# A change to a kernel

A Trainium2 kernel in raw Bass. Each change is traced through the code before it is run; then its result is given, and at the end why.

## The inputs

From the reference program:

~~~python
kernel_name = 'mk_recurrent_d1_jaxref_r8_dd72ae'
_drawn_inputs = setup_inputs
def setup_inputs(seed: int=0):
    np.random.seed(seed)
    _w = jnp.asarray
    def _L0_attn_setup():
        import jax, jax.numpy as jnp
        import numpy as np
        DIM = 512
        N_HEADS = 32
        HEAD_DIM = DIM // N_HEADS
        key = jax.random.key(seed)
        k0, k1, k2, k3, k4 = jax.random.split(key, 5)
        B, T = (2, 256)
        x = jax.random.normal(k0, (B, T, DIM), dtype=jnp.float32)
        s = 1.0 / np.sqrt(DIM)
        wq = jax.random.normal(k1, (DIM, DIM), dtype=jnp.float32) * s
        wk = jax.random.normal(k2, (DIM, HEAD_DIM), dtype=jnp.float32) * s
        wv = jax.random.normal(k3, (DIM, HEAD_DIM), dtype=jnp.float32) * s
        wo = jax.random.normal(k4, (DIM, DIM), dtype=jnp.float32) * s
        return {'x': x, 'wq': wq, 'wk': wk, 'wv': wv, 'wo': wo}
    _L0_attn_in = _L0_attn_setup()
    def _L0_ffn_setup():
        import jax, jax.numpy as jnp
        import numpy as np
        DIM = 512
        HID = 1376
        R = 16
        SCALING = 32.0 / 16.0
        def _lora_linear(x, w, a, b):
            base = jnp.einsum('bsd,od->bso', x, w)
            low = jnp.einsum('bsr,or->bso', jnp.einsum('bsd,rd->bsr', x, a), b)
            return base + low * SCALING
        key = jax.random.key(seed)
        ks = jax.random.split(key, 10)
        s_in = 1.0 / np.sqrt(DIM)
        s_hid = 1.0 / np.sqrt(HID)
        return {'x': jax.random.normal(ks[0], (4, 256, DIM), jnp.float32), 'w1': jax.random.normal(ks[1], (HID, DIM), jnp.float32) * s_in, 'w3': jax.random.normal(ks[2], (HID, DIM), jnp.float32) * s_in, 'w2': jax.random.normal(ks[3], (DIM, HID), jnp.float32) * s_hid, 'lora_A1': jax.random.normal(ks[4], (R, DIM), jnp.float32) * s_in, 'lora_B1': jax.random.normal(ks[5], (HID, R), jnp.float32) * 0.02, 'lora_A3': jax.random.normal(ks[6], (R, DIM), jnp.float32) * s_in, 'lora_B3': jax.random.normal(ks[7], (HID, R), jnp.float32) * 0.02, 'lora_A2': jax.random.normal(ks[8], (R, HID), jnp.float32) * s_hid, 'lora_B2': jax.random.normal(ks[9], (DIM, R), jnp.float32) * 0.02}
    _L0_ffn_in = _L0_ffn_setup()
    _d = {'L0_attn_x': _L0_attn_in['x'], 'L0_attn_wq': _L0_attn_in['wq'], 'L0_attn_wk': _L0_attn_in['wk'], 'L0_attn_wv': _L0_attn_in['wv'], 'L0_attn_wo': _L0_attn_in['wo'], 'L0_ffn_w1': _L0_ffn_in['w1'], 'L0_ffn_w3': _L0_ffn_in['w3'], 'L0_ffn_w2': _L0_ffn_in['w2'], 'L0_ffn_lora_A1': _L0_ffn_in['lora_A1'], 'L0_ffn_lora_B1': _L0_ffn_in['lora_B1'], 'L0_ffn_lora_A3': _L0_ffn_in['lora_A3'], 'L0_ffn_lora_B3': _L0_ffn_in['lora_B3'], 'L0_ffn_lora_A2': _L0_ffn_in['lora_A2'], 'L0_ffn_lora_B2': _L0_ffn_in['lora_B2']}
    _x0 = _d['L0_attn_x']
    _d['L0_attn_x'] = jax.random.normal(jax.random.fold_in(jax.random.key(seed), 1), (4, 256, 512), dtype=_x0.dtype)
    del _x0
    return _d
def setup_inputs(seed=0):
    import zlib
    import numpy as np
    out = dict(_drawn_inputs(seed))
    spreads = {}
    factors = {'L0_ffn_lora_A1': 4.384,
     'L0_ffn_lora_B1': 4.384,
     'L0_ffn_lora_A3': 3.008,
     'L0_ffn_lora_B3': 3.193,
     'L0_ffn_lora_A2': 3.146,
     'L0_ffn_lora_B2': 3.193}
    for name, (base, spread) in spreads.items():
        noise = np.random.default_rng([zlib.crc32(name.encode()), seed]).standard_normal(out[name].shape)
        drawn = base * np.exp(spread * noise) if base else spread * noise
        out[name] = jnp.asarray(drawn.astype(out[name].dtype))
    for name, factor in factors.items():
        out[name] = (out[name] * factor).astype(out[name].dtype)
    return out
~~~

## The kernel

This version passes the check below. Parts that the changes do not touch are left out, as marked.

~~~python
from contextlib import ExitStack
import numpy as np
import concourse.bass as bass
# ... lines 4 to 10 stand in the diff
P = 128
BATCH, SEQ, DIM = 4, 256, 512
TOK = BATCH * SEQ
HALF = TOK // 2
HID, RANK = 1376, 16
HEADS, HDIM = 32, 16
DT = DIM // P
HT = -(-HID // P)
# ... lines 19 to 21 left out
SCORE_SCALE = float(HDIM) ** -0.5
NEG = -1.0e30
UNITS = BATCH * HEADS // 8
RAW_RING = 4
# ... lines 26 to 65 stand in the diff
                if k == 8:
                    steps.append(("q", s // 2 + 1))
            if s >= UNITS - 2 and k == 6:
                steps.append(("ba", "w2", s - UNITS + 2))
    for half in range(2):
        for k in range(HT):
# ... lines 72 to 78 left out
            if half == 0 and k >= HT - 4:
                steps += [("w", "wo", k - HT + 4), ("osplit", 0, k - HT + 4)]
            if half == 1 and 1 <= k < 5:
# ... lines 82 to 97 stand in the diff
    split_no = number(steps, {"w", "ba"})
# ... lines 99 to 104 stand in the diff
        def sem(name):
# ... lines 106 to 131 stand in the diff
        ol = sb("ol", [P, 512])
        rden = sb("rden", [P, 2, 2, 4])
        on = sb("on", [P, 2, P])
# ... lines 135 to 150 stand in the diff
        xhi_ready = sem("xhi_ready")
        xlo_ready = sem("xlo_ready")
        kv_copied = sem("kv_copied")
# ... lines 154 to 156 left out
        max_done = sem("max_done")
# ... lines 158 to 162 left out
        gate_done = sem("gate_done")
        q_hi = sem("q_hi")
        q_lo = sem("q_lo")
        m_ready = sem("m_ready")
        mrow_ready = sem("mrow_ready")
# ... lines 168 to 181 left out
        chain = sem("chain")
        def x_tile(i):
            return g[:, 7 + i // 2, (i % 2) * 512:(i % 2) * 512 + 512]
# ... lines 185 to 190 stand in the diff
                "xt": lambda i: (xlo_ready, i + 1),
                "kv": lambda half: (k_ready, half + 1),
                "vt": lambda half: (v_ready, half + 1),
# ... lines 194 to 200 stand in the diff
                "ot": lambda u: (oT_ready, u + 1),
                "wo": lambda half, d: (s_read, DT * half + d + 1),
            }
            eng.wait_ge(*last_reader[kind](*at))
        def wait_filled(eng, step):
            eng.wait_ge(aux_filled, aux_no[step] + 1)
        def aux(step):
            return bank[AUX0 + aux_no[step] % AUX_RING]
        def split_dst(step, part):
            _, name, i = step
# ... lines 211 to 222 left out
            tile = w13[:, i % 2, 0 if name == "w1" else 1, part, :]
# ... lines 224 to 242 left out
        def g_src(half, k):
            return g[0:hid_rows(k), k, half * HALF:(half + 1) * HALF]
        def o_hi_tile(o):
            return kst[:, o // 2, (o % 2) * 512:(o % 2) * 512 + 512]
        def o_lo_tile(o):
            return qsplit[:, o // 2, o % 2, :]
# ... lines 249 to 259 stand in the diff
                    old = raw_steps[n - RAW_RING]
                    if old[0] == "w":
                        sp.wait_ge(w_lo, split_no[old] + 1)
                    elif old[0] == "ba":
                        sp.wait_ge(merged, merged_no[old] + 1)
                    else:
                        sp.wait_ge(y_ready, old[1] * DT + old[2] + 1)
                kind, name, i = step
                tile = raw[:, n % RAW_RING, :]
                if kind == "fin":
                    half, d = name, i
                    src = xT[d * P:(d + 1) * P, half * HALF:(half + 1) * HALF]
                    dst = tile
                elif name == "wkv":
                    src, dst = wkv, tile[:, 0:DT * KV_ROWS]
                elif name == "wq":
                    src, dst = wq[i], tile
                elif name == "wo":
                    src, dst = wo[i * P:(i + 1) * P, :], tile
                elif name == "w2":
                    src, dst = w2T[i * P:i * P + hid_rows(i), :], tile[0:hid_rows(i)]
                else:
                    main, last = (w1, w1_last) if name == "w1" else (w3, w3_last)
                    if i < HT - 1:
                        src, dst = main[i], tile
                    else:
                        src, dst = last, cut(tile, name, i)
                sp.dma_start(dst, src).then_inc(raw_in[n % RAW_RING], 16)
            def move_queries(k):
                sp.wait_ge(q_lo, k + 1)
                if k >= 2:
                    wait_filled(sp, ("exp", 2 * (k - 2) + 1, 5))
                for blk, part in enumerate((0, 1, 0)):
                    for j in range(4):
# ... lines 294 to 313 stand in the diff
                    sp.dma_start(outT[d * P:(d + 1) * P, half * HALF:(half + 1) * HALF],
                                 y[:, d, :]).then_inc(y_out[d], 16)
            for d in range(DT):
                sp.wait_ge(y_out[d], 32)
        @block.tensor
        def _(pe):
# ... lines 320 to 337 left out
            def kv(step):
# ... lines 339 to 345 left out
                mm.then_inc(aux_filled, 1)
            def vt(step):
                half = step[1]
                ps = take_bank(step)
                pe.wait_ge(kv_copied, half + 1)
                for i in range(4):
                    t0 = half * HALF + i * P
                    mm = pe.transpose(ps[:, i * KV_ROWS:(i + 1) * KV_ROWS], kv_rows[:, t0:t0 + P],
                                      ident[0:KV_ROWS, 0:KV_ROWS])
                mm.then_inc(aux_filled, 1)
            def ba(step):
# ... lines 357 to 370 stand in the diff
                ps = take_bank(step)
                pe.wait_ge(w_lo, split_no[("w", "wq", o)] + 1)
                for c in range(DT):
                    mm = three_passes(ps[:, :], [wq_s[:, o, part, c * P:(c + 1) * P] for part in (0, 1)],
                                      x_parts(c, half), c == 0, c == DT - 1)
                mm.then_inc(aux_filled, 1)
            def ffn1(step):
                _, t, i = step
                half, w, c = i // 8, (i // 4) % 2, i % 4
                m = hid_rows(t)
                if i == 0:
                    pe.wait_ge(w_lo, split_no[("ba", "w1", t)] + 1)
                if i == 4:
                    pe.wait_ge(w_lo, split_no[("ba", "w3", t)] + 1)
                if t == 0 and i % 8 == 0:
                    pe.wait_ge(xlo_ready, 4 * (half + 1))
                if c == 0 and t >= 1:
                    pe.wait_ge(gate_done, 2 * (t - 1) + half + 1)
                ps = bank[2 * half + w]
                mm = three_passes(ps[0:m, :], [w13[:, t % 2, w, part, c * P:c * P + m] for part in (0, 1)],
                                  x_parts(c, half), c == 0, c == DT - 1)
                if c == DT - 1:
                    mm.then_inc(h_ready, 1)
            def causal_scores(step):
                _, u, k = step
                half, o, b2 = unit(u)
                kcol = (2 * half + b2) * SEQ
                st = stack[(u // 2) % 2]
                ps = take_bank(step)
                if k == 0:
# ... lines 401 to 427 stand in the diff
                half, o, b2 = unit(u)
                kcol = (2 * half + b2) * SEQ
# ... lines 430 to 436 stand in the diff
                else:
                    pp, e = (k - 2) // 2, (k - 2) % 2
                    mm = pe.matmul(ps[:, :], kst[0:KROWS, e, kcol:kcol + P],
                                   st[0:KROWS, 2 * pp:2 * pp + 2, b2 * SEQ:(b2 + 1) * SEQ],
                                   start=True, stop=True)
                mm.then_inc(aux_filled, 1)
            def pv(step):
                u = step[1]
                half, o, b2 = unit(u)
                kt = 2 * (2 * half + b2)
                ps = take_bank(step)
# ... lines 448 to 456 left out
                mm.then_inc(aux_filled, 1)
            def olt(step):
# ... lines 459 to 461 left out
                for n in range(4):
                    mm = pe.transpose(ps[:, n * P:(n + 1) * P], ol[:, n * P:(n + 1) * P], ident[:])
                mm.then_inc(aux_filled, 1)
            def ot(step):
                u = step[1]
                ps = take_bank(step)
                pe.wait_ge(on_ready, u + 1)
                for qt in range(2):
                    mm = pe.transpose(ps[:, qt * P:(qt + 1) * P], on[:, qt, :], ident[:])
                mm.then_inc(aux_filled, 1)
# ... lines 472 to 483 stand in the diff
                mm = three_passes(bank[d][:, :], w, [g_entry(half, k, part) for part in (0, 1)],
                                  k == 0, k == HT - 1)
                if k == HT - 1:
                    mm.then_inc(f_ready, 1)
                elif d == DT - 1:
                    mm.then_inc(f_step, 1)
            def out_proj(step):
                _, half, d = step
                ps = take_bank(step)
                if d == 0:
                    pe.wait_ge(o_lo, 4 * (half + 1))
                    pe.wait_ge(w_lo, split_no[("w", "wo", 3)] + 1)
                for o in range(4):
                    mm = three_passes(ps[:, :], [stack[part][:, o, d * P:(d + 1) * P] for part in (0, 1)],
# ... lines 498 to 504 stand in the diff
            for step in steps:
                if step[0] in do:
                    do[step[0]](step)
        @block.scalar
        def _(act):
            def split_weight(step):
# ... lines 511 to 513 left out
                else:
                    n = raw_no[step]
                    act.wait_ge(raw_in[n % RAW_RING], 16 * (n // RAW_RING + 1))
# ... lines 517 to 520 left out
                if name == "w2" and i == 0:
                    wait_filled(act, ("q", UNITS // 2 - 1))
                if name == "w2" and i == 4:
                    act.wait_ge(h_ready, 4 * HT)
# ... lines 525 to 536 stand in the diff
                elif kind == "xt":
                    i = step[1]
                    wait_filled(act, step)
                    nc.scalar.copy(xsplit[:, 0, :, i * P:(i + 1) * P],
                                   aux(step)[:].rearrange("p (c t) -> p c t", c=DT)).then_inc(xhi_ready, 1)
                elif kind == "kv":
                    half = step[1]
                    wait_filled(act, step)
                    nc.scalar.copy(kv_rows[:, half * HALF:(half + 1) * HALF],
                                   aux(step)[0:KV_ROWS, :]).then_inc(kv_copied, 1)
                elif kind == "q":
# ... lines 548 to 551 left out
                    nc.scalar.copy(qsplit[:, k % 2, 0, :], aux(step)[:]).then_inc(q_hi, 1)
                elif kind == "ffn1":
                    _, t, i = step
                    if i % 8 == 3:
                        half = i // 8
                        m = hid_rows(t)
                        act.wait_ge(h_ready, 4 * t + 2 * half + 1)
# ... lines 559 to 570 stand in the diff
                    if k == 0 and u >= 1:
                        wait_filled(act, ("pv", u - 1))
# ... lines 573 to 578 left out
                elif kind == "pv":
# ... lines 580 to 583 left out
                    nc.scalar.copy(ol[:], aux(step)[:]).then_inc(ol_ready, 1)
# ... lines 585 to 603 left out
                elif kind == "osplit":
                    _, half, o = step
                    act.wait_ge(oT_ready, UNITS if half else UNITS // 2)
                    if o == 0:
                        if half == 0:
                            wait_filled(act, ("exp", UNITS - 1, 5))
                        else:
                            wait_filled(act, ("wo", 0, DT - 1))
                    nc.scalar.copy(o_hi_tile(o), oT[:, o, half * HALF:(half + 1) * HALF]).then_inc(o_hi, 1)
                elif kind == "fin":
                    _, half, d = step
# ... lines 615 to 618 left out
                    nc.scalar.activation(u_t[:, d % 2, :], bank[d][:], ACT.Tanh, scale=0.5).then_inc(ftanh, 1)
        @block.vector
        def _(dve):
            links = [0]
            def link(ins):
                links[0] += 1
# ... lines 625 to 664 stand in the diff
                    dve.wait_ge(xhi_ready, i + 1)
                    nc.vector.tensor_tensor(xsplit[:, 1, :, i * P:(i + 1) * P],
                                            aux(step)[:].rearrange("p (c t) -> p c t", c=DT),
                                            xsplit[:, 0, :, i * P:(i + 1) * P].bitcast(F32),
                                            ALU.subtract).then_inc(xlo_ready, 1)
                elif kind == "kv":
                    half = step[1]
# ... lines 672 to 677 stand in the diff
                    link(last)
                    for e in range(2):
                        last = nc.vector.scalar_tensor_tensor(
                            out=kst[64:96, e, cols], in0=aux(step)[64:96, :], scalar=sel[64:96, e:e + 1],
                            in1=kst[64:96, e, cols].bitcast(F32), op0=ALU.mult, op1=ALU.subtract)
                    last.then_inc(k_ready, 1)
# ... lines 684 to 689 stand in the diff
                    ).then_inc(v_ready, 1)
                elif kind == "ba":
                    _, name, i = step
                    n = raw_no[step]
                    wait_filled(dve, step)
                    dve.wait_ge(raw_in[n % RAW_RING], 16 * (n // RAW_RING + 1))
# ... lines 696 to 699 left out
                    rows = hid_rows(i) if name == "w2" else P
# ... lines 701 to 705 left out
                elif kind == "q":
# ... lines 707 to 709 left out
                    nc.vector.tensor_tensor(qsplit[:, k % 2, 1, :], aux(step)[:],
                                            qsplit[:, k % 2, 0, :].bitcast(F32),
                                            ALU.subtract).then_inc(q_lo, 1)
                elif kind == "ffn1":
                    _, t, i = step
                    if i % 8 == 7:
                        half = i // 8
# ... lines 717 to 748 stand in the diff
                    if u >= 1:
                        wait_filled(dve, ("ot", u - 1))
                    v = aux(step)[:].rearrange("p (e a j c) -> p e a j c", e=2, a=2, j=4)
                    link(nc.vector.reciprocal(rden[:], v[:, :, :, :, HDIM]))
                    for qt in range(2):
                        last = nc.vector.tensor_tensor(
# ... lines 755 to 757 left out
                    last.then_inc(on_ready, 1)
                elif kind == "gsplit":
                    _, half, k = step
                    dve.wait_ge(g_hi, half * HT + k + 1)
                    nc.vector.tensor_tensor(g_entry(half, k, 1), g_src(half, k),
                                            g_entry(half, k, 0).bitcast(F32), ALU.subtract).then_inc(g_lo, 1)
                elif kind == "fin":
# ... lines 765 to 771 left out
                    ins.then_inc(f_read, 1)
# ... lines 773 to 776 left out
                    ins = nc.vector.scalar_tensor_tensor(out=y[:, d, :], in0=gate, scalar=0.5,
                                                         in1=aux(("wo", half, d))[:], op0=ALU.mult, op1=ALU.mult)
                    ins.then_inc(s_read, 1)
                    dve.wait_ge(s_read, n + 1)
                    dve.wait_ge(raw_in[r % RAW_RING], 16 * (r // RAW_RING + 1))
                    nc.vector.tensor_tensor(y[:, d, :], y[:, d, :], raw[:, r % RAW_RING, :],
# ... lines 783 to 790 stand in the diff
                                            split_dst(step, 0).bitcast(F32), ALU.subtract).then_inc(w_lo, 1)
                elif kind == "exp" and step[2] % 2 == 1:
                    _, u, k = step
# ... lines 794 to 807 left out
def kernel(L0_attn_x, L0_attn_wq, L0_attn_wk, L0_attn_wv, L0_attn_wo, L0_ffn_w1, L0_ffn_w3, L0_ffn_w2,
# ... lines 809 to 813 left out
    def tiles(w):
# ... lines 815 to 817 left out
        last = wt[:, n * P:].reshape(DT, P, -1).transpose(1, 0, 2)
        return whole, last
    w1, w1_last = tiles(L0_ffn_w1)
    w3, w3_last = tiles(L0_ffn_w3)
# ... lines 822 to 833 stand in the diff
        "A1": L0_ffn_lora_A1, "A3": L0_ffn_lora_A3, "B2T": np.asarray(L0_ffn_lora_B2).T,
        "B1T": np.asarray(L0_ffn_lora_B1).T, "B3T": np.asarray(L0_ffn_lora_B3).T, "A2": L0_ffn_lora_A2,
        "consts": consts,
    }
    arrays = {f"in_{k}": np.ascontiguousarray(v) for k, v in arrays.items()}
    nc = bacc.Bacc("TRN2", target_bir_lowering=False, num_devices=1)
# ... lines 840 to 846 stand in the diff
~~~

## The check

Each version is built for the chip and then run in the instruction-level simulator with its race detector on. The run must end, and the outputs must be finite and agree with the reference within bounds. A version can fail by a data race, a semaphore race, a deadlock, NaN or inf, wrong values, a read of memory that it has not written, or a refusal by the build. The simulator fills memory that was never written with NaN and refuses most reads of bytes that still belong to an earlier tile.

## Change 1, to the kernel above

~~~diff
--- before.py
+++ after.py
@@ -4,7 +4,6 @@
 from concourse import mybir
 F32 = mybir.dt.float32
 F32R = mybir.dt.float32r
-BF16 = mybir.dt.bfloat16
 ALU = mybir.AluOpType
 ACT = mybir.ActivationFunctionType
 AX = mybir.AxisListType
@@ -26,40 +25,41 @@
 AUX0, AUX_RING = 4, 4
 KV_ROWS = 6 * HDIM + HDIM
 Q_DMAS = 12
+M_DMAS = 4
+LROWS = 3 * RANK
 KROWS = 100
+LEAD = 14
 def hid_rows(t):
     return P if t < HT - 1 else HLAST
 def unit(u):
     return u // 8, (u % 8) // 2, u % 2
 def plan():
-    steps = [("ln", 0), ("w", "wkv", 0), ("w", "wq", 0)]
-    steps += [("xt", i) for i in range(4)]
-    steps += [("ln", 1), ("kv", 0)]
-    steps += [("xt", i) for i in range(4, 8)]
-    steps += [("ba", "w1", 0), ("ba", "w3", 0), ("q", 0), ("kv", 1), ("vt", 0), ("vt", 1)]
-    atoms = [("ffn1", t, i) for t in range(HT) for i in range(16)]
-    per_slot = 10
-    at = 0
+    steps = [("ln", 0), ("ln", 1), ("w", "wkv", 0), ("xt", 0), ("xt", 1), ("w", "wq", 0), ("ln", 2),
+             ("xt", 2), ("xt", 3), ("ln", 3), ("kv", 0), ("q", 0), ("xt", 4), ("xt", 5),
+             ("ba", "w1", 0), ("xt", 6), ("xt", 7), ("ba", "w3", 0), ("kv", 1), ("vt", 0), ("vt", 1)]
+    def hidden(n):
+        t, i = n // 16, n % 16
+        ahead = {3: "w1", 7: "w3"}.get(i) if t + 1 < HT else None
+        return [("ffn1", t, i)] + ([("ba", ahead, t + 1)] if ahead else [])
+    for n in range(LEAD):
+        steps += hidden(n)
+    per_slot = -(-(16 * HT - LEAD) // (UNITS + 2))
+    at = LEAD
     for s in range(UNITS + 2):
         for k in range(per_slot):
-            if at < len(atoms):
-                _, t, i = atoms[at]
-                steps.append(atoms[at])
+            if at < 16 * HT:
+                steps += hidden(at)
                 at += 1
-                if t + 1 < HT and i == 3:
-                    steps.append(("ba", "w1", t + 1))
-                if t + 1 < HT and i == 7:
-                    steps.append(("ba", "w3", t + 1))
             a, b, c = s, s - 1, s - 2
             if 0 <= c < UNITS:
                 steps += {0: [("pv", c)], 3: [("olt", c)], 5: [("ot", c)]}.get(k, [])
             if a < UNITS:
                 steps += {0: [("max", a, 0)], 1: [("max", a, 1)], 3: [("max", a, 2)],
-                          4: [("max", a, 3)], 6: [("max", a, 4)], 7: [("max", a, 5)],
-                          9: [("mrow", a, 0), ("mrow", a, 1)]}.get(k, [])
+                          4: [("max", a, 3)], 5: [("max", a, 4)], 6: [("max", a, 5)],
+                          8: [("mrow", a)]}.get(k, [])
             if 0 <= b < UNITS:
-                steps += {2: [("exp", b, 0)], 4: [("exp", b, 1)], 5: [("exp", b, 2)],
-                          6: [("exp", b, 3)], 7: [("exp", b, 4)], 8: [("exp", b, 5)]}.get(k, [])
+                steps += {2: [("exp", b, 0)], 3: [("exp", b, 1)], 4: [("exp", b, 2)],
+                          5: [("exp", b, 3)], 6: [("exp", b, 4)], 7: [("exp", b, 5)]}.get(k, [])
             if s % 2 == 0 and s // 2 + 1 < UNITS // 2:
                 if k == 2 and s // 2 + 1 < 4:
                     steps.append(("w", "wq", s // 2 + 1))
@@ -82,16 +82,26 @@
                 steps.append(("osplit", 1, k - 1))
             if half == 1 and 5 <= k < 9:
                 steps.append(("wo", 1, k - 5))
-            steps += [("ffn2", half, k, d) for d in range(DT)]
+            if half == 0 and k == 0:
+                steps += [("ffn2", 0, 0, 0), ("ffn2", 0, 0, 1)]
+            elif half == 0 and k == 1:
+                steps += [("ffn2", 0, 1, 0), ("ffn2", 0, 1, 1), ("ffn2", 0, 0, 2), ("ffn2", 0, 0, 3),
+                          ("ffn2", 0, 1, 2), ("ffn2", 0, 1, 3)]
+            elif half == 0 or k < HT - 4:
+                steps += [("ffn2", half, k, d) for d in range(DT)]
+            elif k == HT - 1:
+                for d in range(DT):
+                    steps += [("ffn2", 1, kk, d) for kk in range(HT - 4, HT)]
+                    steps.append(("fin", 1, d))
         if half == 0:
             steps += [("wo", 0, d) for d in range(DT)]
-        steps += [("fin", half, d) for d in range(DT)]
+            steps += [("fin", 0, d) for d in range(DT)]
     return steps
 AUX_JOBS = {"xt", "kv", "vt", "ba", "q", "max", "mrow", "exp", "pv", "olt", "ot", "wo"}
 def number(steps, kinds):
     return {s: n for n, s in enumerate(s for s in steps if s[0] in kinds)}
 def mixed_block_kernel(nc, x, xT, wq, wkv, wo, w1, w1_last, w3, w3_last, w2T,
-                       lora_a, lora_b, consts, outT):
+                       first_in, second_in, consts, outT):
     steps = plan()
     aux_no = number(steps, AUX_JOBS)
     aux_steps = list(aux_no)
@@ -99,6 +109,7 @@
     merged_no = number(steps, {"ba"})
     raw_steps = [s for s in steps if s[0] in ("w", "ba", "fin")]
     raw_no = {s: n for n, s in enumerate(raw_steps)}
+    lora_at = {("kv", 0): 0, ("xt", 4): 1, ("ffn1", 0, 0): 2}
     with ExitStack() as ctx:
         def sb(name, shape, dt=F32):
             return ctx.enter_context(nc.sbuf_tensor(name, shape, dt))
@@ -106,26 +117,27 @@
             return ctx.enter_context(nc.semaphore(name))
         bank = [ctx.enter_context(nc.psum_tensor(f"bank{i}", [P, 512], F32)) for i in range(8)]
         ident = sb("ident", [P, P])
-        ident_b = sb("ident_b", [P, P], BF16)
-        mask_f = sb("mask_f", [P, P])
-        mask_b = sb("mask_b", [P, 4, P], BF16)
+        mask = sb("mask", [P, 2 * P])
+        junk = sb("junk", [P, 2 * P])
         sel = sb("sel", [P, 2])
-        lora1 = sb("lora1", [P, HID])
-        lora2 = sb("lora2", [P, DIM])
+        lora_b = sb("lora_b", [P, HID], F32R)
+        lora_a = sb("lora_a", [P, DIM], F32R)
+        lora_a2 = sb("lora_a2", [LROWS, HID], F32R)
+        lora_b2 = sb("lora_b2", [LROWS, DIM], F32R)
         raw = sb("raw", [P, RAW_RING, 512])
         weff = sb("weff", [P, 2, 512])
         xsplit = sb("xsplit", [P, 2, DT, TOK], F32R)
         wq_s = sb("wq_s", [P, 4, 2, 512], F32R)
-        wkv_s = sb("wkv_s", [P, 2, DT, KV_ROWS], F32R)
         w13 = sb("w13", [P, 2, 2, 2, 512], F32R)
         g = sb("g", [P, HT, TOK])
         u_t = sb("u_t", [P, 2, 512])
-        g1 = sb("g1", [P, 512])
         qsplit = sb("qsplit", [P, 2, 2, 512], F32R)
         stack = [sb(f"stack{i}", [P, 4, 512], F32R) for i in range(2)]
+        wkv_s = stack[1][:, 0:2, 0:DT * KV_ROWS].rearrange("p s (c m) -> p s c m", c=DT)
         kst = sb("kst", [P, 2, TOK], F32R)
         vext = sb("vext", [P, 8, 32])
-        negmax = sb("negmax", [P, 2, 4, 2])
+        rowmax = sb("rowmax", [P, 2, 4, 2])
+        mrow = sb("mrow", [16, SEQ])
         msplit = sb("msplit", [P, 2, 4, 4], F32R)
         p0 = sb("p0", [P, 2, 2, 2, SEQ])
         p1 = sb("p1", [P, 2, 4, P])
@@ -135,16 +147,23 @@
         oT = sb("oT", [P, 4, TOK])
         stats = sb("stats", [P, 8, 6])
         mv = sb("mv", [P, 8, 2])
-        lnv = sb("lnv", [P, 5, 8])
+        lnv = sb("lnv", [P, 6, 8])
+        warm = sb("warm", [P, 2])
         y = p0[:].rearrange("p a e b q -> p (a e b q)").rearrange("p (n t) -> p n t", n=4)
         const_in = sem("const_in")
-        lora_in = sem("lora_in")
-        x_in = [sem(f"x_in{h}") for h in range(2)]
+        lora_in = [sem(f"lora_in{r}") for r in range(3)]
+        x_in = [sem(f"x_in{h}") for h in range(4)]
         raw_in = [sem(f"raw_in{i}") for i in range(RAW_RING)]
         q_moved = [sem(f"q_moved{i}") for i in range(2)]
         y_out = [sem(f"y_out{i}") for i in range(4)]
         aux_filled = sem("aux_filled")
-        consts_ready = sem("consts_ready")
+        k_ones = sem("k_ones")
+        v_ones = sem("v_ones")
+        warm_ready = sem("warm_ready")
+        lora_hi = sem("lora_hi")
+        lora_lo = sem("lora_lo")
+        lora_ready = sem("lora_ready")
+        m_moved = sem("m_moved")
         var_ready = sem("var_ready")
         std_ready = sem("std_ready")
         xn_ready = sem("xn_ready")
@@ -185,6 +204,14 @@
         def xn_tile(i):
             return g[:, 3 + i // 2, (i % 2) * 512:(i % 2) * 512 + 512]
         kv_rows = g[0:KV_ROWS, 2, :]
+        g_flat = g[:].rearrange("p t n -> p (t n)")
+        p0_flat = p0[:].rearrange("p a e b q -> p (a e b q)")
+        lora_first = [(lora_a[0:LROWS, :], g_flat[0:LROWS, HID:HID + DIM], 0),
+                      (lora_a[64:64 + LROWS, :], g_flat[64:64 + LROWS, HID:HID + DIM], 1),
+                      (lora_a2[:], p0_flat[0:LROWS, 0:HID], 2)]
+        lora_second = [(lora_b[0:LROWS, :], g_flat[0:LROWS, 0:HID], 0),
+                       (lora_b[64:64 + LROWS, :], g_flat[64:64 + LROWS, 0:HID], 1),
+                       (lora_b2[:], p0_flat[0:LROWS, HID:HID + DIM], 2)]
         def wait_read(eng, step):
             kind, *at = step
             last_reader = {
@@ -194,7 +221,7 @@
                 "ba": lambda name, i: (merged, merged_no[step] + 1),
                 "q": lambda k: (q_lo, k + 1),
                 "max": lambda u, k: (max_done, 6 * u + k + 1),
-                "mrow": lambda u, qt: (mrow_ready, 2 * u + qt + 1),
+                "mrow": lambda u: (mrow_ready, u + 1),
                 "exp": lambda u, k: (exp_done, 6 * u + k + 1),
                 "pv": lambda u: (ol_ready, u + 1),
                 "olt": lambda u: (on_ready, u + 1),
@@ -249,11 +276,14 @@
         block = ctx.enter_context(nc.Block())
         @block.sync
         def _(sp):
-            for i in range(4):
-                sp.dma_start(x_tile(i), x[i * P:(i + 1) * P, :]).then_inc(x_in[0], 16)
+            def load_x(h):
+                for i in (2 * h, 2 * h + 1):
+                    sp.dma_start(x_tile(i), x[i * P:(i + 1) * P, :]).then_inc(x_in[h], 16)
+            load_x(0)
             sp.dma_start(ident[:], consts[:, 0:P]).then_inc(const_in, 16)
-            sp.dma_start(mask_f[:], consts[:, P:2 * P]).then_inc(const_in, 16)
-            sp.dma_start(sel[:], consts[:, 2 * P:2 * P + 2]).then_inc(const_in, 16)
+            sp.dma_start(mask[:], consts[:, P:3 * P]).then_inc(const_in, 16)
+            sp.dma_start(sel[:], consts[:, 3 * P:3 * P + 2]).then_inc(const_in, 16)
+            load_x(1)
             def load_raw(step):
                 n = raw_no[step]
                 if n >= RAW_RING:
@@ -294,20 +324,34 @@
                         sp.dma_start(stack[k % 2][32 * blk:32 * blk + 32, j, :].bitcast(F32),
                                      qsplit[32 * j:32 * j + 32, k % 2, part, :].bitcast(F32)
                                      ).then_inc(q_moved[k % 2], 16)
-            for n in range(2):
-                load_raw(raw_steps[n])
-            for i in range(4, 8):
-                sp.dma_start(x_tile(i), x[i * P:(i + 1) * P, :]).then_inc(x_in[1], 16)
-            for r in range(3):
-                sp.dma_start(lora1[32 * r:32 * r + RANK, :], lora_b[r]).then_inc(lora_in, 16)
-                sp.dma_start(lora2[32 * r:32 * r + RANK, :], lora_a[r]).then_inc(lora_in, 16)
-            for n in range(2, RAW_RING):
-                load_raw(raw_steps[n])
+            def move_maxima(u):
+                b2 = u % 2
+                sp.wait_ge(mrow_ready, u + 1)
+                for j in range(4):
+                    sp.dma_start(stack[(u // 2) % 2][96:100, j, b2 * SEQ:(b2 + 1) * SEQ].bitcast(F32),
+                                 mrow[4 * j:4 * j + 4, :]).then_inc(m_moved, 16)
+            def load_lora(r):
+                for factors, came in ((lora_second, second_in), (lora_first, first_in)):
+                    dst = factors[r][1]
+                    for n in range(3):
+                        rows = slice(n * RANK, (n + 1) * RANK)
+                        sp.dma_start(dst[rows, :], came[r]).then_inc(lora_in[r], 16)
+            load_raw(raw_steps[0])
+            load_x(2)
+            load_raw(raw_steps[1])
+            load_lora(0)
+            load_x(3)
+            load_raw(raw_steps[2])
+            load_lora(1)
+            load_raw(raw_steps[3])
+            load_lora(2)
             for step in steps:
                 if step in raw_no and raw_no[step] + RAW_RING < len(raw_steps):
                     load_raw(raw_steps[raw_no[step] + RAW_RING])
                 if step[0] == "q":
                     move_queries(step[1])
+                if step[0] == "mrow":
+                    move_maxima(step[1])
                 if step[0] == "fin":
                     _, half, d = step
                     sp.wait_ge(y_ready, half * DT + d + 1)
@@ -357,14 +401,16 @@
                 _, name, i = step
                 ps = take_bank(step)
                 m = hid_rows(i)
+                r = {"w1": 0, "w3": 1, "w2": 2}[name]
+                first, second = lora_first[r][0], lora_second[r][0]
+                if i == 0:
+                    pe.wait_ge(lora_ready, r + 1)
                 if name == "w2":
-                    mm = pe.matmul(ps[0:m, :], lora1[64:64 + RANK, i * P:i * P + m],
-                                   lora2[64:64 + RANK, :], start=True, stop=True)
+                    mm = pe.matmul(ps[0:m, :], first[:, i * P:i * P + m], second, start=True, stop=True)
                 else:
-                    r = 0 if name == "w1" else 32
                     for c in range(DT):
-                        mm = pe.matmul(ps[:, c * P:c * P + m], lora2[r:r + RANK, c * P:(c + 1) * P],
-                                       lora1[r:r + RANK, i * P:i * P + m], start=True, stop=True)
+                        mm = pe.matmul(ps[:, c * P:c * P + m], first[:, c * P:(c + 1) * P],
+                                       second[:, i * P:i * P + m], start=True, stop=True)
                 mm.then_inc(aux_filled, 1)
             def q(step):
                 half, o, _ = unit(2 * step[1])
@@ -401,27 +447,22 @@
                     pe.wait_ge(q_moved[(u // 2) % 2], 16 * Q_DMAS * (u // 4 + 1))
                     if u == 0:
                         pe.wait_ge(k_ready, 2)
-                        pe.wait_ge(consts_ready, 1)
                 if k < 4:
-                    pe.matmul(ps[:, :], st[0:96, k, b2 * SEQ + P:b2 * SEQ + 2 * P],
-                              kst[0:96, :, kcol:kcol + SEQ], start=True, stop=False)
-                    mm = pe.matmul(ps[:].rearrange("p (e k) -> p e k", e=2)[:, :, P:2 * P], ident_b[:],
-                                   mask_b[:, 0:2, :], start=False, stop=True)
+                    mm = pe.matmul(ps[:, :], st[0:96, k, b2 * SEQ + P:b2 * SEQ + 2 * P],
+                                   kst[0:96, :, kcol:kcol + SEQ], start=True, stop=True)
                 else:
                     for n in range(2):
-                        pe.matmul(ps[:, 256 * n:256 * n + 256],
-                                  st[0:96, 2 * (k - 4) + n, b2 * SEQ:b2 * SEQ + P],
-                                  kst[0:96, :, kcol:kcol + P], start=(n == 0), stop=False,
-                                  skip_group_check=True)
-                    mm = pe.matmul(ps[:, :], ident_b[:], mask_b[:], start=False, stop=True,
-                                   skip_group_check=True)
+                        mm = pe.matmul(ps[:, 256 * n:256 * n + 256],
+                                       st[0:96, 2 * (k - 4) + n, b2 * SEQ:b2 * SEQ + P],
+                                       kst[0:96, :, kcol:kcol + P], start=True, stop=True)
                 mm.then_inc(aux_filled, 1)
             def max_rows(step):
-                _, u, qt = step
+                u = step[1]
                 ps = take_bank(step)
                 pe.wait_ge(m_ready, u + 1)
-                for j in range(4):
-                    mm = pe.transpose(ps[0:4, j * P:(j + 1) * P], msplit[:, qt, j, :].bitcast(F32), ident[:])
+                for qt in range(2):
+                    mm = pe.transpose(ps[0:16, qt * P:(qt + 1) * P],
+                                      msplit[:, qt].rearrange("p j r -> p (j r)").bitcast(F32), ident[:])
                 mm.then_inc(aux_filled, 1)
             def shifted_scores(step):
                 _, u, k = step
@@ -430,7 +471,9 @@
                 st = stack[(u // 2) % 2]
                 ps = take_bank(step)
                 if k == 0:
-                    pe.wait_ge(mrow_ready, 2 * (u + 1))
+                    pe.wait_ge(m_moved, 16 * M_DMAS * (u + 1))
+                    if u == 0:
+                        pe.wait_ge(k_ones, 3)
                 if k < 2:
                     mm = pe.matmul(ps[:, :], kst[0:KROWS, k, kcol + P:kcol + 2 * P],
                                    st[0:KROWS, :, b2 * SEQ + P:b2 * SEQ + 2 * P], start=True, stop=True)
@@ -472,12 +515,12 @@
             def ffn2(step):
                 _, half, k, d = step
                 m = hid_rows(k)
+                if half == 0 and k == 0 and d % 2 == 0:
+                    pe.wait_ge(gate_done, 2 * HT - 1 + d // 2)
                 if d == 0:
                     pe.wait_ge(g_lo, half * HT + k + 1)
                     if half == 0:
                         pe.wait_ge(w_lo, split_no[("ba", "w2", k)] + 1)
-                        if k == 0:
-                            pe.wait_ge(gate_done, 2 * HT)
                 if k == 0 and half == 1:
                     pe.wait_ge(f_read, d + 1)
                 w = [split_dst(("ba", "w2", k), part)[:, d * P:(d + 1) * P] for part in (0, 1)]
@@ -498,7 +541,6 @@
                                       [o_hi_tile(o), o_lo_tile(o)], o == 0, o == 3)
                 mm.then_inc(aux_filled, 1)
             pe.wait_ge(const_in, 48)
-            pe.wait_ge(lora_in, 96)
             do = {"xt": xt, "kv": kv, "vt": vt, "ba": ba, "q": q, "ffn1": ffn1, "max": causal_scores,
                   "mrow": max_rows, "exp": shifted_scores, "pv": pv, "olt": olt, "ot": ot,
                   "ffn2": ffn2, "wo": out_proj}
@@ -525,12 +567,22 @@
                 if name == "wo" and i == 0:
                     wait_filled(act, ("exp", UNITS - 1, 5))
                 nc.scalar.copy(split_dst(step, 0), split_src(step)).then_inc(w_hi, 1)
+            def split_lora(r):
+                act.wait_ge(lora_in[r], 96)
+                nc.scalar.copy(lora_second[r][0], lora_second[r][1]).then_inc(lora_hi, 1)
+                nc.scalar.copy(lora_first[r][0], lora_first[r][1]).then_inc(lora_hi, 1)
+                act.wait_ge(lora_lo, 2 * r + 2)
+                nc.scalar.copy(lora_second[r][0][0:RANK], lora_second[r][1][0:RANK]).then_inc(lora_ready, 1)
+            act.wait_ge(warm_ready, 1)
+            nc.scalar.activation(warm[:, 1:2], warm[:, 0:1], ACT.Sqrt)
             for step in steps:
                 kind = step[0]
+                if step in lora_at:
+                    split_lora(lora_at[step])
                 if kind == "ln":
-                    act.wait_ge(var_ready, step[1] + 1)
                     h = step[1]
-                    nc.scalar.activation(lnv[:, 1, 4 * h:4 * h + 4], lnv[:, 0, 4 * h:4 * h + 4],
+                    act.wait_ge(var_ready, h + 1)
+                    nc.scalar.activation(lnv[:, 1, 2 * h:2 * h + 2], lnv[:, 0, 2 * h:2 * h + 2],
                                          ACT.Sqrt).then_inc(std_ready, 1)
                 elif kind in ("w", "ba"):
                     split_weight(step)
@@ -559,12 +611,11 @@
                         nc.scalar.activation(u_t[0:m, half, :], bank[2 * half][0:m, :], ACT.Tanh,
                                              scale=0.5).then_inc(tanh_done, 1)
                 elif kind == "mrow":
-                    _, u, qt = step
-                    b2 = u % 2
+                    u = step[1]
                     wait_filled(act, step)
-                    nc.scalar.copy(stack[(u // 2) % 2][96:100, :, b2 * SEQ + qt * P:b2 * SEQ + (qt + 1) * P],
-                                   aux(step)[0:4, :].rearrange("p (j t) -> p j t", j=4)
-                                   ).then_inc(mrow_ready, 1)
+                    if u >= 1:
+                        act.wait_ge(m_moved, 16 * M_DMAS * u)
+                    nc.scalar.copy(mrow[:], aux(step)[0:16, 0:SEQ]).then_inc(mrow_ready, 1)
                 elif kind == "exp":
                     _, u, k = step
                     wait_filled(act, step)
@@ -625,40 +676,31 @@
                 ins.then_inc(chain, 1)
                 dve.wait_ge(chain, links[0])
             def layernorm(h):
-                dve.wait_ge(x_in[h], 64)
-                cols = slice(4 * h, 4 * h + 4)
-                for i in range(4 * h, 4 * h + 4):
-                    link(nc.vector.bn_stats(stats[:, i, :], x_tile(i)))
-                    link(nc.vector.bn_aggr(mv[:, i, :], stats[:, i, :]))
+                dve.wait_ge(x_in[h], 32)
+                two = range(2 * h, 2 * h + 2)
+                cols = slice(2 * h, 2 * h + 2)
+                for i in two:
+                    last = nc.vector.bn_stats(stats[:, i, :], x_tile(i))
+                link(last)
+                for i in two:
+                    last = nc.vector.bn_aggr(mv[:, i, :], stats[:, i, :])
+                link(last)
                 nc.vector.tensor_scalar(lnv[:, 0, cols], mv[:, cols, 1], LN_EPS, None,
                                         ALU.add).then_inc(var_ready, 1)
                 dve.wait_ge(std_ready, h + 1)
                 link(nc.vector.reciprocal(lnv[:, 2, cols], lnv[:, 1, cols]))
-                link(nc.vector.tensor_tensor(lnv[:, 3, cols], lnv[:, 2, cols], lnv[:, 2, cols], ALU.mult))
-                link(nc.vector.tensor_tensor(lnv[:, 3, cols], lnv[:, 3, cols], lnv[:, 0, cols], ALU.mult))
-                link(nc.vector.tensor_scalar(lnv[:, 3, cols], lnv[:, 3, cols], -0.5, 1.5, ALU.mult, ALU.add))
-                link(nc.vector.tensor_tensor(lnv[:, 4, cols], lnv[:, 2, cols], lnv[:, 3, cols], ALU.mult))
-                for i in range(4 * h, 4 * h + 4):
-                    nc.vector.tensor_scalar(xn_tile(i), x_tile(i), mv[:, i, 0:1], lnv[:, 4, i:i + 1],
+                link(nc.vector.scalar_tensor_tensor(out=lnv[:, 3, cols], in0=lnv[:, 2, cols], scalar=-0.5,
+                                                    in1=lnv[:, 2, cols], op0=ALU.mult, op1=ALU.mult))
+                link(nc.vector.tensor_tensor(lnv[:, 4, cols], lnv[:, 3, cols], lnv[:, 0, cols], ALU.mult))
+                link(nc.vector.scalar_tensor_tensor(out=lnv[:, 5, cols], in0=lnv[:, 4, cols], scalar=1.5,
+                                                    in1=lnv[:, 2, cols], op0=ALU.add, op1=ALU.mult))
+                for i in two:
+                    nc.vector.tensor_scalar(xn_tile(i), x_tile(i), mv[:, i, 0:1], lnv[:, 5, i:i + 1],
                                             ALU.subtract, ALU.mult).then_inc(xn_ready, 1)
-            def constants():
-                dve.wait_ge(const_in, 48)
-                nc.vector.tensor_copy(ident_b[:], ident[:])
-                for n in range(4):
-                    nc.vector.tensor_copy(mask_b[:, n, :], mask_f[:])
-                link(nc.vector.memset(kst[96:P, :, :].bitcast(F32), 1.0))
-                for e in range(2):
-                    last = nc.vector.tensor_scalar(kst[96:P, e, :], kst[96:P, e, :].bitcast(F32),
-                                                   sel[96:P, e:e + 1], None, ALU.mult)
-                link(last)
-                link(nc.vector.memset(vext[:], 0.0))
-                nc.vector.memset(vext[:, :, HDIM:HDIM + 1], 1.0).then_inc(consts_ready, 1)
             for step in steps:
                 kind = step[0]
                 if kind == "ln":
                     layernorm(step[1])
-                    if step[1] == 0:
-                        constants()
                 elif kind == "xt":
                     i = step[1]
                     wait_filled(dve, step)
@@ -672,6 +714,8 @@
                     cols = slice(half * HALF, (half + 1) * HALF)
                     wait_filled(dve, step)
                     dve.wait_ge(kv_copied, half + 1)
+                    if half == 0:
+                        dve.wait_ge(const_in, 48)
                     for e in range(2):
                         last = nc.vector.tensor_scalar(kst[0:96, e, cols], aux(step)[0:96, :],
                                                        sel[0:96, e:e + 1], None, ALU.mult)
@@ -684,6 +728,7 @@
                 elif kind == "vt":
                     half = step[1]
                     wait_filled(dve, step)
+                    dve.wait_ge(v_ones, 2)
                     nc.vector.tensor_copy(
                         vext[:, 4 * half:4 * half + 4, 0:HDIM],
                         aux(step)[:, 0:4 * KV_ROWS].rearrange("p (i r) -> p i r", i=4)[:, :, 96:KV_ROWS]
@@ -717,32 +762,36 @@
                         m = hid_rows(t)
                         dve.wait_ge(tanh_done, 2 * t + half + 1)
                         link(nc.vector.scalar_tensor_tensor(
-                            out=g1[0:m], in0=u_t[0:m, half, :], scalar=1.0, in1=bank[2 * half][0:m, :],
+                            out=u_t[0:m, half, :], in0=u_t[0:m, half, :], scalar=1.0, in1=bank[2 * half][0:m, :],
                             op0=ALU.add, op1=ALU.mult))
                         dve.wait_ge(h_ready, 4 * t + 2 * half + 2)
                         nc.vector.scalar_tensor_tensor(
-                            out=g_src(half, t), in0=g1[0:m], scalar=0.5, in1=bank[2 * half + 1][0:m, :],
+                            out=g_src(half, t), in0=u_t[0:m, half, :], scalar=0.5, in1=bank[2 * half + 1][0:m, :],
                             op0=ALU.mult, op1=ALU.mult).then_inc(gate_done, 1)
                 elif kind == "max":
                     _, u, k = step
                     wait_filled(dve, step)
                     if k < 4:
-                        out = negmax[:, 1, k, :]
-                        src = aux(step)[:].rearrange("p (h k) -> p h k", h=2)
+                        heads = [(aux(step)[:, e * SEQ:(e + 1) * SEQ], mask[:], rowmax[:, 1, k, e:e + 1])
+                                 for e in range(2)]
                     else:
-                        out = negmax[:, 0, 2 * (k - 4):2 * (k - 4) + 2, :].rearrange("p j e -> p (j e)")
-                        src = aux(step)[:].rearrange("p (h k) -> p h k", h=4)
-                    ins = nc.vector.tensor_reduce(out, src, AX.X, ALU.max, negate=True)
-                    ins.then_inc(max_done, 1)
+                        heads = [(aux(step)[:, n * P:(n + 1) * P], mask[:, P:2 * P],
+                                  rowmax[:, 0, 2 * (k - 4) + n // 2, n % 2:n % 2 + 1]) for n in range(4)]
+                    for scores, m, out in heads:
+                        last = nc.vector.tensor_tensor_reduce(
+                            out=junk[:, 0:scores.shape[1]], in0=scores, in1=m, scale=1.0, scalar=-3.0e38,
+                            op0=ALU.add, op1=ALU.max, accum_out=out)
+                    last.then_inc(max_done, 1)
                     if k == 5:
                         dve.wait_ge(max_done, 6 * u + 6)
                         if u >= 1:
-                            wait_filled(dve, ("mrow", u - 1, 1))
-                        nm = negmax[:].rearrange("p a j e -> p (a j) e")
+                            wait_filled(dve, ("mrow", u - 1))
+                        rm = rowmax[:].rearrange("p a j e -> p (a j) e")
                         ms = msplit[:].rearrange("p a j e -> p (a j) e")
-                        link(nc.vector.tensor_copy(ms[:, :, 0:2], nm))
-                        nc.vector.tensor_tensor(ms[:, :, 2:4], nm, ms[:, :, 0:2].bitcast(F32),
-                                                ALU.subtract).then_inc(m_ready, 1)
+                        link(nc.vector.tensor_scalar(ms[:, :, 0:2], rm, -1.0, None, ALU.mult))
+                        nc.vector.scalar_tensor_tensor(
+                            out=ms[:, :, 2:4], in0=rm, scalar=-1.0, in1=ms[:, :, 0:2].bitcast(F32),
+                            op0=ALU.mult, op1=ALU.subtract).then_inc(m_ready, 1)
                 elif kind == "olt":
                     u = step[1]
                     wait_filled(dve, step)
@@ -783,8 +832,28 @@
                                             ALU.add).then_inc(y_ready, 1)
         @block.gpsimd
         def _(pool):
+            def lora_rows(r):
+                first, first_raw, _ = lora_first[r]
+                second, second_raw, _ = lora_second[r]
+                pool.wait_ge(lora_hi, 2 * r + 2)
+                nc.gpsimd.tensor_tensor(second[0:32], second_raw[0:32], second[0:32].bitcast(F32),
+                                        ALU.subtract).then_inc(lora_lo, 1)
+                nc.gpsimd.tensor_tensor(first[32:LROWS], first_raw[32:LROWS], first[32:LROWS].bitcast(F32),
+                                        ALU.subtract).then_inc(lora_lo, 1)
+            nc.gpsimd.memset(warm[:], 1.0).then_inc(warm_ready, 1)
+            nc.gpsimd.memset(kst[96:P, :, :].bitcast(F32), 1.0).then_inc(k_ones, 1)
+            nc.gpsimd.memset(vext[:], 0.0).then_inc(v_ones, 1)
+            pool.wait_ge(v_ones, 1)
+            nc.gpsimd.memset(vext[:, :, HDIM:HDIM + 1], 1.0).then_inc(v_ones, 1)
+            pool.wait_ge(const_in, 48)
+            pool.wait_ge(k_ones, 1)
+            for e in range(2):
+                nc.gpsimd.tensor_scalar(kst[96:P, e, :], kst[96:P, e, :].bitcast(F32), sel[96:P, e:e + 1],
+                                        None, ALU.mult).then_inc(k_ones, 1)
             for step in steps:
                 kind = step[0]
+                if step in lora_at:
+                    lora_rows(lora_at[step])
                 if kind in ("w", "ba"):
                     pool.wait_ge(w_hi, split_no[step] + 1)
                     nc.gpsimd.tensor_tensor(split_dst(step, 1), split_src(step),
@@ -822,12 +891,12 @@
     wq, _ = tiles(np.asarray(L0_attn_wq).T)
     wkv = np.concatenate([np.asarray(L0_attn_wk)] * 6 + [np.asarray(L0_attn_wv)], axis=1)
     wkv = wkv.reshape(DT, P, KV_ROWS).transpose(1, 0, 2).reshape(P, DT * KV_ROWS)
-    consts = np.zeros((P, 2 * P + 2), np.float32)
+    consts = np.zeros((P, 3 * P + 2), np.float32)
     consts[:, 0:P] = np.eye(P)
-    consts[:, P:2 * P] = np.where(np.arange(P)[None, :] > np.arange(P)[:, None], NEG, 0.0)
+    consts[:, 2 * P:3 * P] = np.where(np.arange(P)[None, :] > np.arange(P)[:, None], NEG, 0.0)
     for e in range(2):
-        consts[0:96, 2 * P + e] = (np.arange(96) // HDIM) % 2 == e
-        consts[96:100, 2 * P + e] = np.arange(4) % 2 == e
+        consts[0:96, 3 * P + e] = (np.arange(96) // HDIM) % 2 == e
+        consts[96:100, 3 * P + e] = np.arange(4) % 2 == e
     arrays = {
         "x": x, "xT": x.T, "wq": wq, "wkv": wkv, "wo": L0_attn_wo, "w1": w1, "w1_last": w1_last,
         "w3": w3, "w3_last": w3_last, "w2T": np.asarray(L0_ffn_w2).T,
@@ -840,7 +909,7 @@
     ap = {k[3:]: nc.dram_tensor(k, v.shape, F32, kind="ExternalInput").ap() for k, v in arrays.items()}
     outT = nc.dram_tensor("outT", (DIM, TOK), F32, kind="ExternalOutput").ap()
     mixed_block_kernel(nc, ap["x"], ap["xT"], ap["wq"], ap["wkv"], ap["wo"], ap["w1"], ap["w1_last"],
-                       ap["w3"], ap["w3_last"], ap["w2T"], [ap["A1"], ap["A3"], ap["B2T"]],
-                       [ap["B1T"], ap["B3T"], ap["A2"]], ap["consts"], outT)
+                       ap["w3"], ap["w3_last"], ap["w2T"], [ap["A1"], ap["A3"], ap["A2"]],
+                       [ap["B1T"], ap["B3T"], ap["B2T"]], ap["consts"], outT)
     r = run_bass_kernel_spmd(nc, [arrays], core_ids=[0])
     return np.ascontiguousarray(r.results[0]["outT"].T).reshape(BATCH, SEQ, DIM)
~~~

### Trace

1. Hunks in order.
- `BF16`, `ident_b`, `mask_b`, `g1`, `negmax` and `consts_ready` go; `M_DMAS`, `LROWS`=48 and `LEAD` come.
- `plan()`: four `ln` steps, one `mrow` per unit, `max`/`exp` slots moved, `ffn2`/`fin` reordered.
- New buffers: `mask`, `junk`, four F32R LoRA tiles, `rowmax`, `mrow`, `warm`; `wkv_s` now lies in `stack[1]`.
- LoRA factors are staged raw in `g_flat` and `p0_flat`.
- SP: `load_x`, `load_lora`, `move_maxima`.
- PE: `ba` waits on `lora_ready`; the mask matmuls go; `exp` waits on `m_moved` and `k_ones`; `ffn2` splits the `gate_done` wait.
- ACT: `split_lora`, warm Sqrt, copy into `mrow`.
- DVE: shorter layernorm, in-place gate on `u_t`, `tensor_tensor_reduce` into `junk`.
- Pool: constants, `lora_rows`.
- Host: wider `consts`, `A2` and `B2T` swapped.

2. Plan. HT=11, UNITS=16, `per_slot` = ceil(162/18) = 9, so k runs 0 to 8 and `k == 8` still issues `q`. Order per slot s: pv(s-2), max0, max1, exp0, olt, max2, exp1, max3, exp2, ot, max4, exp3, max5, exp4, exp5, mrow(s). `aux_no` follows this list, so the ring of four banks stays consistent.

3. LoRA semaphores. `load_lora(r)` issues 2×3 DMAs, 96 in all, matching `act.wait_ge(lora_in[r], 96)`; `x_in[h]` gets 2×16 = 32. ACT's two copies raise `lora_hi` to 2r+2, Pool's two subtracts raise `lora_lo` to 2r+2, ACT waits for that and raises `lora_ready` to r+1. Does ACT's first visit stall in a cycle? At `("kv", 0)` it waits on Pool, which before that runs `w wkv` and `w wq`, needing only `w_hi` 1 and 2, both issued earlier by ACT. `ba w1 0` on PE follows `kv 0`; `ba w3 0` follows `xt 4`; `ba w2` follows `ffn1 0 0`. No cycle forms.

4. LoRA values. `second` rows 0:16 end as hi (recopied), 16:32 as lo, 32:48 as hi; `first` rows 0:32 are hi, 32:48 lo. The 48-row contraction gives hi·hi + hi·lo + lo·hi. Pool operands start at 0, 32, 64 or 96, with both inputs on the same start partition. For w2, `first` is `lora_a2` (48×1376, from A2) and `second` is `lora_b2` (48×512, from B2T), agreeing with the host swap.

5. Staging overlap. Columns 0:1888 of `g_flat` are `g` tiles 0 and 1; `kv_rows` is tile 2. The first gate write to tile 0 follows `h_ready`, which follows `w_lo` of `ba w3 0`, `aux_filled`, `lora_ready` 2 and `lora_lo` 4, so the raw reads are complete. For `p0`: ACT's last raw read increments `lora_ready` to 3; PE waits for 3 only at `ba w2 0`, in slot 14. The first `exp` write to `p0` comes in slot 1 on ACT. The ACT `exp` lines are left out. A chain exists through ACT's later `mrow` copy for u=0, `mrow_ready`, SP, `m_moved` 64, PE `exp 0 0` and `aux_filled`; ScalarE's queue is FIFO, so this reuse looks covered.

6. `wkv_s` in `stack[1]`. The first overwrite is `move_queries(1)`, after `q_lo` 2, which follows PE's `q 1`. `kv 1` is earlier on PE, and the Trainium skill, page "PSUM — Partial Sum Buffer", states that matmuls complete in program order. That chain orders the overwrite.

7. `move_maxima`. Transposing `msplit[:, qt]` gives row 4j+r, so `mrow[4*j:4*j+4]` lands in rows 96:100 of head slot j, 256 columns wide. Can increments of two units mix on `m_moved`? The DMAs of unit u wait on `mrow_ready` u+1, and ACT gives that only after `act.wait_ge(m_moved, 16 * M_DMAS * u)`. For u=1 that is 64, for u=15 it is 960; all earlier DMAs have landed. PE waits 64(u+1), and unit u+1's DMAs start only once that value is reached, so any value at or above it implies unit u is complete. Rows 96:100 for unit u were last read by `exp(u-4)`, far earlier on PE than `mrow(u)`. No deadlock on SP: `mrow(s)` precedes `q` at k=8, and `exp(s, 0)` comes in slot s+1.

8. The `max` step on DVE. For k<4 the loop issues two instructions, for k≥4 four:
`out=junk[:, 0:scores.shape[1]], ... accum_out=out`, then only `last.then_inc(max_done, 1)`.
For u=0, k=0: e=0 writes `junk[:, 0:256]`, and e=1 writes `junk[:, 0:256]` again. Is anything between them? The loop holds no `link`, no increment and no wait. For k=4 four writes hit `junk[:, 0:128]` back to back. Across steps, `wait_filled` waits on PE's `aux_filled` only, and `dve.wait_ge(max_done, 6 * u + 6)` occurs only after k=5. The removed `tensor_reduce` calls wrote disjoint slices of `negmax` and had no such overlap. The Trainium skill, page "VectorE: DVE Perf Modes", says the drain after an op is no visibility fence and that an instruction that is not held can start before the earlier one has finished. Is e=1 held? Its PSUM input, SBUF input and output all start in quadrant 0, as for e=0, and the scalars are immediates, so by that model it is not. Two writes to the same bytes stand with nothing ordering their completion. `junk` is never read, so values are unharmed, but it is an unordered write-after-write on every schedule. This kernel itself spaces same-engine rewrites with semaphores, as in `pool.wait_ge(v_ones, 1)` between two memsets.

9. Max values. `mask` is zeros then the causal triangle, matching keys 0:128 and 128:256 for query tile 1; `mask[:, P:2*P]` serves tile 0. One tensor input comes from PSUM, which is legal. `start=True` on both halves of a bank is harmless since nothing accumulates. `ms` gets −max as hi, then −max − hi as lo.

10. In-place gate. `u_t[0:m, half]` is now written by DVE and read by its second op, which increments `gate_done`. The next tanh for that half waits `h_ready`, and PE waits `gate_done` ≥ 2(t−1)+half+1 at c==0 first, which closes it. The `fin` tanh into `u_t` follows `ffn2`, which waits `gate_done` 21 for d=0 and 22 for d=2; its own waits are left out.

11. `ffn2` order. Banks 0 and 1 are freed at 21, banks 2 and 3 at 22. `ffn2 0 0 1` follows d=0 on PE. `f_step` fires at d=3 for k=0 then k=1, in order; in half 1 the last group raises `f_step` for kk=7, 8, 9 only at d=3, after `fin 1 0` to `fin 1 2`. The waiters on `f_step` and `g_entry` are left out, so a late hang or overwrite there is not decided.

12. Constants. `k_ones` reaches 3 after the memset and two multiplies; PE waits for it at u=0. `v_ones` 2 guards `vt`. `const_in` 48 is awaited by DVE at `kv 0`, before any `mask` read. `warm` is read at column 0 and written at column 1 after `warm_ready`. Space: the LoRA tiles add about 7.5 KiB and `junk` and `mrow` 1 KiB each, while `wkv_s` (3.5 KiB), `g1` (2 KiB) and the bf16 constants go; growth is about 3 KiB.

13. Weighing. The repeated write to `junk` in step 8 is certain, met at the first `max` step in slot 0. A build refusal over space or over the new reduce would come earlier but is only possible; the `ffn2` tail is later and undecided. The remaining doubt is whether the detector flags a write-after-write on one engine. The forecast is a data race on `junk`.

Verdict before the run: it fails with a data race (chance of passing: 36 in 100).

### Result

The version failed with a data race.

~~~text
RaceCondition: Serialization hazard (Pool instruction with Q7 core 6 writing SBUF partitions 96-111 then Pool instruction with Q7 core 0 writing SBUF partitions 96-111): the earlier instruction is Pool instruction #5 and engine Pool is only synchronized with Pool instructions through #4 when the current instruction issues; two Q7 cores both reading, or both writing, the same 16 SBUF partitions at the same time can corrupt data and hang the Pool engine (seen on trn2 hardware). Make the Pool engine wait for the earlier instruction's completion before it issues the current one.
Earlier instruction:
I-4245 :  PL Memset out=[dt.float32@warm_set:[[2, 128], [1, 2]]] mode=Const constant=1065353216  update:S[warm_ready]++1
Current instruction:
I-4246 :  PL Memset out=[dt.float32@kst_set+196608:[[2048, 32], [1, 2048]]] mode=Const constant=1065353216  update:S[k_ones]++1
~~~

## Trying a fix

The message names two Pool memsets. The earlier, #5, fills `warm` from partition 0, so core 6 writes 96-111; the current one fills `kst[96:P]` from 96, so core 0 writes 96-111. Only instructions through #4 are known complete. The fault was set off by the added constant code on Pool, which follows the `warm` memset with the `kst` one and no wait. The slip recurs: that memset to `vext[:]`, the second `vext` memset to the `kst` multiplies, and those to the first weight split. `lora_rows` repeats it: `first[32:LROWS]` starts at 32 or 96, and `second[0:32]` for r=1 at 64, beside splits that likely start at 0. Each change of start partition needs a Pool wait on completion; existing semaphores supply it without moving rows.

~~~diff
--- before.py
+++ after.py
@@ -842,17 +842,22 @@
                                         ALU.subtract).then_inc(lora_lo, 1)
             nc.gpsimd.memset(warm[:], 1.0).then_inc(warm_ready, 1)
+            pool.wait_ge(warm_ready, 1)
             nc.gpsimd.memset(kst[96:P, :, :].bitcast(F32), 1.0).then_inc(k_ones, 1)
+            pool.wait_ge(k_ones, 1)
             nc.gpsimd.memset(vext[:], 0.0).then_inc(v_ones, 1)
             pool.wait_ge(v_ones, 1)
             nc.gpsimd.memset(vext[:, :, HDIM:HDIM + 1], 1.0).then_inc(v_ones, 1)
             pool.wait_ge(const_in, 48)
-            pool.wait_ge(k_ones, 1)
+            pool.wait_ge(v_ones, 2)
             for e in range(2):
                 nc.gpsimd.tensor_scalar(kst[96:P, e, :], kst[96:P, e, :].bitcast(F32), sel[96:P, e:e + 1],
                                         None, ALU.mult).then_inc(k_ones, 1)
+            pool.wait_ge(k_ones, 3)
             for step in steps:
                 kind = step[0]
                 if step in lora_at:
+                    pool.wait_ge(w_lo, sum(s in split_no for s in steps[:steps.index(step)]))
                     lora_rows(lora_at[step])
+                    pool.wait_ge(lora_lo, 2 * lora_at[step] + 2)
                 if kind in ("w", "ba"):
                     pool.wait_ge(w_hi, split_no[step] + 1)
~~~

Every printed change of start partition on Pool now has a completion wait. The `w_lo` counts come to 2, 2 and 4, all raised by earlier Pool splits, and `lora_lo` is 2, 4 and 6, so no wait depends on a later instruction. No storage is added. The hidden risks are the repeated `junk` writes of step 8, which this run did not reach a ruling on, and the left-out `f_step` waiters. A pass is somewhat more likely than not. Chance of passing: 58 in 100.

The patched version failed with a data race.

~~~text
RaceCondition: Single-core race (core 0)
WRITE(junk) without proper synchronization with prior op WRITE(junk) which is DVE instruction #70, but this WRITE is only synchronized with DVE instructions through #67.
Prior Instruction I-3364 : DVE TENSOR_TENSOR_REDUCE_ADD_MAX wait:S[aux_filled]>=18 out=[dt.float32@junk_set:[[256, 128], [1, 256]], dt.float32@rowmax_set+8:[[16, 128], [1, 1]]] in=[dt.float32@bank5_set:[[512, 128], [1, 256]], dt.float32@mask_set:[[256, 128], [1, 256]], -300000000000000000000000000000000000000, 1] isa_opcode=174 verify=True op_name=TENSOR_TENSOR_REDUCE_ADD_MAX rd1_en=True subdim=0 shape=CustomDveShape.TTSS imm2=0.0 row=1 perf_max=0 stateful=False 
[cut]
~~~

### A second try, on top of the first

The first fault is gone: the run passes the Pool hazard and reaches the write that step 8 predicted. The prior instruction, DVE #70, waits for `aux_filled` 18 and reads bank5. Seventeen aux steps precede `("max", 0, 0)`, so its index is 17 and its bank 4 + 17 % 4 = 5; the output at `rowmax` element 8 is e=0. The next instruction, likely e=1, writes the same 256 columns of `junk`, with DVE known complete only through #67. The message is cut there. The fault was set off by `out=junk[:, 0:scores.shape[1]]` in a loop without `link`. Later steps repeat it, since `max_done` is awaited only after k=5. This repair puts a wait between rewrites inside a step and at each step with k above 0; separate slices would still be reused.

~~~diff
--- before.py
+++ after.py
@@ -778,8 +778,12 @@
                         heads = [(aux(step)[:, n * P:(n + 1) * P], mask[:, P:2 * P],
                                   rowmax[:, 0, 2 * (k - 4) + n // 2, n % 2:n % 2 + 1]) for n in range(4)]
-                    for scores, m, out in heads:
+                    if k:
+                        dve.wait_ge(max_done, 6 * u + k)
+                    for n, (scores, m, out) in enumerate(heads):
                         last = nc.vector.tensor_tensor_reduce(
                             out=junk[:, 0:scores.shape[1]], in0=scores, in1=m, scale=1.0, scalar=-3.0e38,
                             op0=ALU.add, op1=ALU.max, accum_out=out)
+                        if n < len(heads) - 1:
+                            link(last)
                     last.then_inc(max_done, 1)
                     if k == 5:
~~~

Inside a step each reduce but the last raises `chain` and is awaited; the last raises `max_done`. A step with k above 0 awaits 6u+k, which earlier steps have raised, and k=0 follows the wait for 6u+6 at the previous k=5. All waits are for earlier DVE instructions, so no cycle forms, and no storage is added. Attention and the reordered `ffn2` tail, with left-out waits on `f_step`, have not run yet, so a later fault stays possible. Chance of passing: 71 in 100.

The patched version passed the check.

The run confirms that the Pool waits and the ordered `junk` rewrites together pass; the version was not run on a chip. The waits cure both faults and give up overlap between successive reduces and around `lora_rows`. `junk` is read nowhere in the printed code, so ordering its rewrites changes no value there. The first patch's waits on `k_ones` 3, `w_lo` and `lora_lo` are not proven one by one, and they rest on left-out split lines: the try takes the splits to start at partition 0. "Every printed change of start partition" is false: `second[0:32]` to `first[32:LROWS]` gets none, and needs none, being disjoint. For the same reason "Each change of start partition needs a Pool wait" is too strict.

## Why change 1 failed

The first message supplies the deciding rule: two Q7 cores must not both write, or both read, the same 16 partitions at once, even in different tensors. The Trainium skill, page "GPSIMD Engine Reference", agrees that consecutive Pool instructions are no barrier between cores. Before the change VectorE ran the `kst` memset, and there was no `warm`. The first message says that such an overlap can corrupt data and hang the Pool engine, as seen on trn2.

The second message gives another rule: a repeated write to the same bytes by a later VectorE instruction must be ordered after the earlier one.

The trace in hindsight. The verdict named the right kind of failure, but not the one that came first: the run stopped on Pool before it reached `junk`. The race that steps 8 and 13 forecast is real for the detector and showed once the Pool fault was gone. What is false is step 13's view that the remaining doubt was the detector's treatment of that write. Step 4 listed Pool start partitions and step 12 counted `k_ones` and `v_ones`, but neither compared neighbouring Pool instructions by partition range. Steps 5, 10 and 11 rested on left-out ACT `exp`, `fin` and `f_step` lines. The patched version keeps `tensor_tensor_reduce`, the `p0` staging and the `ffn2` tail, which settles those doubts for the simulator only.

To carry over. When no wait makes one GpSimd compute instruction complete before a later one issues, compare the partition ranges and start partitions of their reads, and those of their writes, not only their bytes. Where both read or both write the same 16 partitions on different cores, as in writes of `[0:128]` then `[96:128]`, Pool must first wait for the earlier instruction's completion. Off TensorE, a scratch output that is never read still needs its rewrites ordered.
